# A change to a kernel

A Trainium2 kernel in raw Bass. Each change is traced through the code before it is run; then its result is given, and at the end why.

## The kernel

This version passes the check below.

~~~python
from contextlib import ExitStack
import concourse.bass as bass
from concourse import mybir
F32 = mybir.dt.float32
ACT = mybir.ActivationFunctionType
ALU = mybir.AluOpType
AX_X = mybir.AxisListType.X
P = 128
BLUR = (1, 3, 3, 1)
BLURS = (1, 6, 15, 20, 15, 6, 1)
V_A0, V_B0, V_E1, V_E2, V_D3, V_SB1, V_SB2, NVEC = range(8)
W_S0, W_D3, W_C, W_E2, W_A0, NPV = range(6)
def modulated_conv_kernel(nc, x, cond, weights, biases, mod_w, mod_b, out):
    B, C, L = x.shape
    LAYERS, _, _, K = weights.shape
    STYLE = cond.shape[1]
    PAIRS = B // 2
    SCALE2 = 1.0 / (C * K * K)
    SCALE = float(SCALE2 ** 0.5)
    EPS = 1e-8
    BP = B + 2
    NR, NF, NH = 3, 5, 7
    EDGE = 3
    XW = L + 6
    NO, NE = 259, 260
    NM, NQ = 256, 128
    BASE = 508
    LATE = 4
    NX, NO_T, NW = 4, 7, 3
    ctx = ExitStack()
    with ctx:
        def sb(name, shape, dt=F32):
            return ctx.enter_context(nc.sbuf_tensor(name, shape, dt))
        def ps(name, shape):
            return ctx.enter_context(nc.psum_tensor(name, shape, F32))
        def sem(name):
            return ctx.enter_context(nc.semaphore(name))
        def bufs(make, name, n, *a):
            return [make(f"{name}{s}", *a) for s in range(n)]
        ident = sb("ident", [P, P])
        wn = sb("wn", [C, LAYERS, C, K])
        mwn = sb("mwn", [P, 2, STYLE])
        cn = sb("cn", [B, STYLE])
        bn = sb("bn", [2 * LAYERS, C])
        biases2 = sb("biases2", [P, 2, LAYERS])
        mbias, bias = biases2[:, 0], biases2[:, 1]
        mwT = sb("mwT", [P, LAYERS, C])
        cT = sb("cT", [P, B])
        style = sb("style", [P, LAYERS, B])
        style2 = sb("style2", [P, LAYERS, B])
        wsq = sb("wsq", [C, LAYERS, C, K])
        wsum = sb("wsum", [C, LAYERS, C])
        wsumT = sb("wsumT", [C, LAYERS, C])
        dt_ = sb("dt_", [P, LAYERS, B])
        dq = sb("dq", [P, LAYERS, B])
        dr = sb("dr", [P, LAYERS, B])
        da = sb("da", [P, LAYERS, B])
        dm = sb("dm", [P, LAYERS, B])
        vec = sb("vec", [P, NVEC, BP])
        pvec = sb("pvec", [P, NPV, PAIRS])
        cid2 = sb("cid2", [C, 12, C])
        cid1 = sb("cid1", [C, 8, C])
        coef = sb("coef", [C, len(BLUR), 1])
        prod = sb("prod", [C, K, len(BLUR), C])
        F_st = sb("F_st", [P, NF + 3, C])
        V_st = sb("V_st", [P, K, C])
        G_mv = sb("G_mv", [P, K, C])
        w0T = sb("w0T", [P, K, C])
        w2T = sb("w2T", [P, K, C])
        sqrt_warm = sb("sqrt_warm", [P, 1])
        pe_warm = sb("pe_warm", [P, 256])
        y_st = sb("y_st", [P, 6, C])
        z_st = sb("z_st", [P, 3, P])
        o_st = sb("o_st", [P, 3, C])
        xe = sb("xe", [C, 2, B, 8])
        xse = sb("xse", [C, 2, B, 8])
        x0e = sb("x0e", [P, 2, B, 7])
        ye = sb("ye", [P, 2, B, 6])
        ze = sb("ze", [P, 2, B, 5])
        yc = sb("yc", [P, B])
        zc = sb("zc", [P, B])
        oe = sb("oe", [C, B, 2, EDGE])
        oep = sb("oep", [P, PAIRS, 2, EDGE])
        xin = bufs(sb, "xin", NX, [P, XW])
        w0s = bufs(sb, "w0s", 2, [P, K, C])
        u = bufs(sb, "u", 2, [P, 2, 3, 260])
        uu = bufs(sb, "uu", 2, [P, 2, 2, 2, NQ + 1])
        A_sb = sb("A_sb", [P, K, C])
        R_sb = bufs(sb, "R_sb", 2, [P, NR, C])
        Hw = bufs(sb, "Hw", NW, [P, 2, NH + 7, C])
        t_sb = bufs(sb, "t_sb", 2, [P, 2, NQ])
        s_sb = bufs(sb, "s_sb", 2, [P, 2, NM])
        z_sb = bufs(sb, "z_sb", 2, [P, 2, 2 * NM])
        e_sb = sb("e_sb", [P, 2, NM])
        ot = bufs(sb, "ot", NO_T, [P, L])
        p_m2 = ps("p_m2", [P, 2, 512])
        p_m13 = ps("p_m13", [P, 2, 2, 256])
        p_lo = ps("p_lo", [P, 2, 512])
        p_le = ps("p_le", [P, 2, 512])
        p_R, p_H, p_Ho = p_lo, p_le[:, 0], p_le[:, 1]
        padded = sem("padded")
        warm_made = sem("warm_made")
        zeroed = sem("zeroed")
        ident_made = sem("ident_made")
        w_loaded = sem("w_loaded")
        mw_loaded = sem("mw_loaded")
        cond_loaded = sem("cond_loaded")
        b_loaded = sem("b_loaded")
        e_loaded = sem("e_loaded")
        x_loaded = bufs(sem, "x_loaded", NX)
        put = {n: sem(f"put_{n}") for n in ("styleT", "bias", "w0T", "w2T", "wsumT", "style", "demod",
                                            "GT", "FT", "oT", "x0e", "ye", "ze", "oe", "yc", "zc", "oc")}
        coef_made = sem("coef_made")
        blur_step = sem("blur_step")
        copied = {n: sem(f"copied_{n}") for n in ("styleT", "wsumT", "w0T", "G_mv", "V_st", "F_st", "w2T", "o_st")}
        made = {n: sem(f"made_{n}") for n in ("cid", "bias", "wsum", "style2", "dt", "s0", "e2", "e1", "a0", "vec", "y_st", "z_st",
                                              "zc", "xse", "x0e", "ye", "ze", "yc", "c", "oe", "oep", "F_dup")}
        dve_step = sem("dve_step")
        act_step = sem("act_step")
        sqrt_done = sem("sqrt_done")
        w0s_made = sem("w0s_made")
        lo_done = sem("lo_done")
        le_done = sem("le_done")
        uo_made = sem("uo_made")
        ud_made = sem("ud_made")
        uu_made = sem("uu_made")
        A_made = sem("A_made")
        R_done = sem("R_done")
        R_evac = sem("R_evac")
        H_done = sem("H_done")
        H_evac = sem("H_evac")
        H_added = sem("H_added")
        H_sums1 = sem("H_sums1")
        H_sums = sem("H_sums")
        H_placed = bufs(sem, "H_placed", NW)
        H_crossed = sem("H_crossed")
        m2_done = sem("m2_done")
        m1_done = sem("m1_done")
        mid_done = sem("mid_done")
        m13_done = sem("m13_done")
        t_made = sem("t_made")
        s_made = sem("s_made")
        e_made = sem("e_made")
        z_made = sem("z_made")
        out_made = sem("out_made")
        edge_put = sem("edge_put")
        stored = bufs(sem, "stored", NO_T)
        def wait(eng, s, value):
            if value > 0:
                eng.wait_ge(s, value)
        def placed(p):
            return p // NW + (p % NW > 0)
        def sum_blocks(eng, p):
            eng.wait_ge(H_added, p + 1)
            w = Hw[p % NW]
            eng.tensor_tensor(w[:, 0, 9:6:-1], w[:, 0, 2:7:2], w[:, 0, 1:6:2], ALU.add).then_inc(H_sums1, 1)
            eng.tensor_tensor(w[:, 0, 12:14], w[:, 0, 6:1:-4], w[:, 0, 4::-4], ALU.add).then_inc(H_sums, 1)
            eng.wait_ge(H_sums1, p + 1)
            eng.tensor_tensor(w[:, 0, 10], w[:, 0, 7], w[:, 0, 8], ALU.add).then_inc(H_sums, 1)
            eng.tensor_tensor(w[:, 0, 11], w[:, 0, 9], w[:, 0, 0], ALU.add).then_inc(H_sums, 1)
        def col(v, n):
            return vec[:, v, n:n + 1]
        def pcol(v, p):
            return pvec[:, v, p:p + 1]
        block = ctx.enter_context(nc.Block())
        @block.gpsimd
        def _(pool):
            pool.memset(ident[:], 0.0).then_inc(zeroed, 1)
            pool.wait_ge(zeroed, 1)
            pool.affine_select(out=ident[:], in_=ident[:], compare_op=ALU.not_equal, fill=1.0, base=0,
                               pattern=[[-1, P]], channel_multiplier=1).then_inc(ident_made, 1)
            for t in (z_st, xe, x0e, ye, ze, y_st):
                pool.memset(t[:], 0.0).then_inc(zeroed, 1)
            for j, v in enumerate(BLUR):
                pool.memset(coef[:, j], v / 4).then_inc(coef_made, 1)
            pool.wait_ge(made["e2"], 1)
            pool.wait_ge(w_loaded, 16)
            pool.wait_ge(zeroed, 7)
            pool.wait_ge(coef_made, len(BLUR))
            n = len(BLUR)
            for k in range(K):
                pool.tensor_tensor(prod[:, k], wn[:, 1, :, k].unsqueeze(1).to_broadcast([C, n, C]),
                                   coef[:].to_broadcast([C, n, C]), ALU.mult).then_inc(blur_step, 1)
            for k in range(K):
                pool.wait_ge(blur_step, K + k)
                pool.tensor_tensor(y_st[0:C, k:k + n], y_st[0:C, k:k + n], prod[:, k], ALU.add).then_inc(blur_step, 1)
            pool.wait_ge(blur_step, 2 * K)
            pool.tensor_copy(y_st[C:P, 4:6], y_st[0:C, 2:4]).then_inc(made["y_st"], 1)
            pool.wait_ge(copied["F_st"], 1)
            pool.tensor_copy(F_st[C:P, NF:], F_st[0:C, 0:3]).then_inc(made["F_dup"], 1)
            pool.wait_ge(copied["w2T"], 1)
            for dst, src in ((z_st[C:P, 0, 0:C], w2T[C:P, 0]), (z_st[0:C, 1, 0:C], w2T[0:C, 1]),
                             (z_st[0:C, 1, C:P], w2T[0:C, 0]), (z_st[C:P, 1, 0:C], w2T[C:P, 2]),
                             (z_st[C:P, 1, C:P], w2T[C:P, 1]), (z_st[0:C, 2, C:P], w2T[0:C, 2])):
                pool.tensor_copy(dst, src).then_inc(made["z_st"], 1)
            pool.wait_ge(made["s0"], 1)
            pool.wait_ge(e_loaded, 32)
            for side in range(2):
                pool.tensor_tensor(xse[:, side], xe[:, side],
                                   style[0:C, 0, :].unsqueeze(2).to_broadcast([C, B, 8]), ALU.mult)\
                    .then_inc(made["xse"], 1)
            def put_edges(p):
                pool.wait_ge(made["oep"], 2)
                wait(pool, stored[p % NO_T], 16 * (p // NO_T))
                ends = ot[p % NO_T][:]
                ends = bass.AP(ends.tensor, ends.offset, [list(ends.ap[0]), [L - EDGE, 2], [1, EDGE]])
                pool.tensor_copy(ends, oep[:, p]).then_inc(edge_put, 1)
            sum_blocks(pool, 1)
            for p in range(PAIRS):
                if p + 2 < PAIRS:
                    sum_blocks(pool, p + 2)
                for q in range(LATE) if p == LATE - 1 else (p,) if p >= LATE else ():
                    put_edges(q)
        @block.sync
        def _(sp):
            sp.dma_start(mwn[:], mod_w.rearrange("(t l) c s -> (l c) t s", t=2)).then_inc(mw_loaded, 16)
            sp.dma_start(wn[:], weights.rearrange("l o i k -> o l i k")).then_inc(w_loaded, 16)
            def load(p):
                wait(sp, le_done, p - NX + 1)
                wait(sp, out_made, p - NX + 1)
                sp.dma_start(xin[p % NX][:, 1:1 + L], x[2 * p:2 * p + 2].rearrange("a c l -> (a c) l"))\
                    .then_inc(x_loaded[p % NX], 16)
            def place_H(p):
                w = Hw[p % NW]
                sp.wait_ge(H_sums, 3 * (p + 1))
                sp.wait_ge(H_evac, p + 1)
                sp.dma_start(w[C:P, 1], w[0:C, 0]).then_inc(H_placed[p % NW], 16)
                sp.dma_start(w[0:C, 1], w[C:P, 0]).then_inc(H_placed[p % NW], 16)
            def store(p):
                sp.wait_ge(out_made, p + 1)
                sp.wait_ge(edge_put, p + 1)
                sp.dma_start(out[2 * p:2 * p + 2].rearrange("a c l -> (a c) l"), ot[p % NO_T][:])\
                    .then_inc(stored[p % NO_T], 16)
            sp.wait_ge(padded, NX)
            for p in range(4):
                load(p)
            sp.wait_ge(zeroed, 3)
            sp.dma_start(xe[:, 0, :, 1:8], x[:, :, 0:7].rearrange("b c n -> c b n")).then_inc(e_loaded, 16)
            sp.dma_start(xe[:, 1, :, 0:7], x[:, :, L - 7:L].rearrange("b c n -> c b n")).then_inc(e_loaded, 16)
            place_H(1)
            for p in range(PAIRS):
                if p + 2 < PAIRS:
                    place_H(p + 2)
                if p + 4 < PAIRS:
                    load(p + 4)
                if LATE - 1 <= p < 2 * LATE - 2:
                    store(2 * (p - LATE + 1))
                    sp.wait_ge(H_done, p + 4)
                    store(2 * (p - LATE + 1) + 1)
                if p >= 2 * LATE - 2:
                    store(p)
            for s in range(NO_T):
                sp.wait_ge(stored[s], 16 * len(range(s, PAIRS, NO_T)))
        @block.tensor
        def _(pe):
            def taps_transposed(l, bank, c0):
                for k in range(K):
                    for h in range(2):
                        ins = pe.matmul(bank[h * C:(h + 1) * C, c0 + k * C:c0 + (k + 1) * C],
                                        wn[:, l, :, k], ident[0:C, 0:C], start=True, stop=True)
                return ins
            def blurred_taps(l, bank, cid, n):
                for k in range(K):
                    for h in range(2):
                        b0 = 2 + h - k
                        ins = pe.matmul(bank[h * C:(h + 1) * C, 0:n * C], wn[:, l, :, k],
                                        cid[:, b0:b0 + 2 * n - 1:2, :], start=(k == 0), stop=(k == K - 1),
                                        skip_group_check=True)
                return ins
            b_m13 = [p_m13[:, h].rearrange("p a n -> p (a n)") for h in range(2)]
            pe.wait_ge(warm_made, 1)
            for _ in range(4):
                pe.matmul(p_le[:, 1, 0:256], pe_warm[:, 0:P], pe_warm[:], start=True, stop=True)
            pe.wait_ge(ident_made, 1)
            pe.wait_ge(mw_loaded, 16)
            pe.wait_ge(cond_loaded, 16)
            pe.transpose(p_m2[:, 0, 2 * P:2 * P + B], cn[:], ident[0:B, 0:B])
            for t in range(2):
                ins = pe.transpose(p_m2[:, 0, t * P:(t + 1) * P], mwn[:, t, :], ident[:])
            ins.then_inc(put["styleT"], 1)
            pe.wait_ge(b_loaded, 32)
            for h in range(2):
                ins = pe.matmul(p_le[h * C:(h + 1) * C, 1, 0:2 * LAYERS], bn[:], ident[0:2 * LAYERS, 0:2 * LAYERS],
                                start=True, stop=True)
            ins.then_inc(put["bias"], 1)
            pe.wait_ge(copied["styleT"], 1)
            for l in range(LAYERS):
                for h in range(2):
                    ins = pe.matmul(p_m2[h * C:(h + 1) * C, 1, l * B:(l + 1) * B], mwT[:, l], cT[:],
                                    start=True, stop=True, skip_group_check=True)
            ins.then_inc(put["style"], 1)
            pe.wait_ge(w_loaded, 16)
            taps_transposed(0, b_m13[0], 0).then_inc(put["w0T"], 1)
            pe.wait_ge(made["wsum"], 1)
            for l in range(LAYERS):
                ins = pe.transpose(p_lo[0:C, 0, l * C:(l + 1) * C], wsum[:, l, :], ident[0:C, 0:C])
            ins.then_inc(put["wsumT"], 1)
            for a in range(K):
                for h in range(2):
                    ins = pe.matmul(b_m13[1][h * C:(h + 1) * C, a * C:(a + 1) * C], wn[:, 3, :, K - 1 - a],
                                    ident[0:C, 0:C], start=True, stop=True)
            ins.then_inc(put["GT"], 1)
            pe.wait_ge(copied["wsumT"], 1)
            pe.wait_ge(made["style2"], 1)
            for l in range(LAYERS):
                for h in range(2):
                    ins = pe.matmul(p_m2[h * C:(h + 1) * C, 0, 256 + l * B:256 + (l + 1) * B], wsumT[:, l],
                                    style2[0:C, l, :], start=True, stop=True, skip_group_check=True)
            ins.then_inc(put["demod"], 1)
            def layer0(p, bank, n, first, done):
                for k in range(K):
                    for s in range(2):
                        rows = slice(s * C, (s + 1) * C)
                        for h in range(2):
                            i0 = h * BASE + first + k
                            ins = pe.matmul(bank[h * C:(h + 1) * C, s, 0:n], w0s[p % 2][rows, k, :],
                                            xin[p % NX][rows, i0:i0 + 2 * n - 1:2], start=(k == 0),
                                            stop=(k == K - 1), skip_group_check=True)
                ins.then_inc(done, 1)
            def layer0_odd(p):
                pe.wait_ge(w0s_made, p + 1)
                pe.wait_ge(x_loaded[p % NX], 16 * (p // NX + 1))
                wait(pe, uo_made, p)
                if p > 0:
                    pe.wait_ge(R_evac, 2 * (p + 1))
                wait(pe, e_made, p - 1)
                layer0(p, p_lo, NO, 1, lo_done)
            def layer0_even(p):
                wait(pe, ud_made, p)
                wait(pe, H_evac, min(p + 1, PAIRS))
                wait(pe, H_added, min(p + 1, PAIRS))
                layer0(p, p_le, NE, 0, le_done)
            def compose_R(p):
                pe.wait_ge(A_made, p + 1)
                wait(pe, R_evac, 2 * p)
                pe.wait_ge(uo_made, max(p, 1))
                for b, (even, odd) in enumerate((((slice(0, 3, 2), 0, 2), (slice(1, 2), 0, 1)),
                                                 ((slice(1, 2), 1, 1), (slice(0, 3, 2), 0, 2)),
                                                 ((slice(0, 3, 2), 1, 2), (slice(1, 3), 1, 2)))):
                    for s in range(2):
                        rows = slice(s * C, (s + 1) * C)
                        for h, (blocks, to, n) in enumerate((even, odd)):
                            ins = pe.matmul(p_R[h * C:(h + 1) * C, s, to * C:(to + n) * C], V_st[rows, K - 1 - b, :],
                                            A_sb[rows, blocks, :], start=(b == 0),
                                            stop=(b == K - 1), skip_group_check=True)
                ins.then_inc(R_done, 1)
            def compose_H(p):
                wait(pe, H_evac, p)
                wait(pe, H_added, p)
                pe.wait_ge(R_evac, 2 * (p + 1))
                pe.wait_ge(ud_made, max(p, 1))
                def part(bank, row, s, f, a, n, to, **k):
                    rows = slice(row * C, (row + 1) * C)
                    return pe.matmul(bank[s * C:(s + 1) * C, to * C:(to + n) * C], F_st[rows, f, :],
                                     R_sb[s][rows, a:a + n].rearrange("p a c -> p (a c)"), skip_group_check=True, **k)
                for c in range(NF):
                    for s in range(2):
                        part(p_H, 0, s, c, 0, 2 if c < 3 else 3, c, start=(c == 0), stop=(c == NF - 1))
                        if c < NF - 1:
                            part(p_Ho, 1, s, c, 0, 2, c + 1, start=(c == 0), stop=False)
                if p == 0:
                    pe.wait_ge(made["F_dup"], 1)
                for c in range(3):
                    for s in range(2):
                        ins = part(p_Ho, 1, s, NF + c, 2, 1, c + 2, start=False, stop=(c == 2))
                ins.then_inc(H_done, 1)
            def tap(p, h, s, blk):
                return Hw[p % NW][h * C:(h + 1) * C, 0 if h == s else 1, blk, :]
            def product(p, bank, j, blocks):
                for k, blk in enumerate(blocks):
                    for s in range(2):
                        for h in range(2):
                            ins = pe.matmul(bank(h)[s * C:(s + 1) * C], tap(p, h, s, blk),
                                            u[p % 2][h * C:(h + 1) * C, s, j, k:k + NM], start=(k == 0),
                                            stop=(k == len(blocks) - 1), skip_group_check=True)
                return ins
            def part(p, bank, blocks, moving):
                for k, blk in enumerate(blocks):
                    for s in range(2):
                        for h in range(2):
                            ins = pe.matmul(bank(h)[s * C:(s + 1) * C], tap(p, h, s, blk),
                                            moving(slice(h * C, (h + 1) * C), s, k), start=(k == 0),
                                            stop=(k == len(blocks) - 1), skip_group_check=True)
                return ins
            def product_2(p):
                if p == 0:
                    pe.wait_ge(H_crossed, 2)
                else:
                    pe.wait_ge(H_placed[p % NW], 32 * placed(p))
                pe.wait_ge(uo_made, p + 1)
                wait(pe, s_made, p)
                w, ww = u[p % 2], uu[p % 2]
                part(p, lambda h: p_m2[:, h, 0:NQ], (10, 11),
                     lambda rows, s, k: w[rows, s, 1, 2 * k + 1:2 * k + 2 * NQ:2])
                pe.wait_ge(uu_made, 2 * (p + 1))
                part(p, lambda h: p_m2[:, h, NQ:2 * NQ], (7, 9), lambda rows, s, k: ww[rows, s, 1, 0, k:k + NQ])
                part(p, lambda h: p_m2[:, h, 2 * NQ:3 * NQ], (8, 0), lambda rows, s, k: ww[rows, s, 1, 1, k:k + NQ])\
                    .then_inc(m2_done, 1)
            def product_1(p):
                if p < PAIRS - 1:
                    wait(pe, z_made, 2 * p)
                bank = p_m13[:, :, 0] if p < PAIRS - 1 else p_le
                ww = uu[p % 2]
                part(p, lambda h: bank[:, h, 0:NQ], (6, 2), lambda rows, s, k: ww[rows, s, 0, 0, k:k + NQ])
                part(p, lambda h: bank[:, h, NQ:2 * NQ], (4, 0), lambda rows, s, k: ww[rows, s, 0, 1, k:k + NQ])\
                    .then_inc(m1_done, 1)
            def product_1_mid(p):
                pe.wait_ge(ud_made, p + 1)
                pe.wait_ge(uo_made, min(p + 2, PAIRS))
                pe.wait_ge(R_evac, 2 * min(p + 3, PAIRS))
                wait(pe, e_made, p)
                w = u[p % 2]
                part(p, lambda h: p_lo[:, h, 2 * NQ:3 * NQ], (12, 13),
                     lambda rows, s, k: w[rows, s, 0, 2 * k + 1:2 * k + 2 * NQ:2]).then_inc(mid_done, 1)
            def product_3(p):
                wait(pe, z_made, 2 * p)
                product(p, lambda h: p_m13[:, h, 1, 0:NM], 2, (5, 3, 1)).then_inc(m13_done, 1)
            layer0_odd(0)
            layer0(0, p_le, NE, 0, le_done)
            pe.wait_ge(copied["V_st"], 1)
            compose_R(0)
            pe.wait_ge(made["cid"], 1)
            pe.wait_ge(made["dt"], 1)
            blurred_taps(1, p_m2[:, 1], cid2, NF).then_inc(put["FT"], 1)
            taps_transposed(2, b_m13[0], 256).then_inc(put["w2T"], 1)
            pe.wait_ge(made["vec"], 1)
            for k in range(K):
                for h in range(2):
                    ins = pe.matmul(p_m2[h * C:(h + 1) * C, 0, 0:B], wn[:, 1, :, k], vec[0:C, V_B0, 0:B],
                                    start=(k == 0), stop=(k == K - 1), skip_group_check=True)
            ins.then_inc(put["yc"], 1)
            pe.wait_ge(copied["F_st"], 1)
            compose_H(0)
            compose_R(1)
            blurred_taps(3, b_m13[1], cid1, 3).then_inc(put["oT"], 1)
            pe.wait_ge(made["z_st"], 6)
            pe.wait_ge(made["yc"], 1)
            pe.wait_ge(copied["w2T"], 1)
            for k in range(3):
                ins = pe.matmul(p_m13[:, 0, 0, 0:B], z_st[:, k, :], yc[:], start=(k == 0), stop=(k == 2))
            ins.then_inc(put["zc"], 1)
            compose_H(1)
            pe.wait_ge(made["zc"], 1)
            pe.wait_ge(copied["o_st"], 1)
            for k in range(3):
                for h in range(2):
                    ins = pe.matmul(p_m13[h * C:(h + 1) * C, 1, 0, 0:B], o_st[:, k, :], zc[:], start=(k == 0),
                                    stop=(k == 2), skip_group_check=True)
            ins.then_inc(put["oc"], 1)
            p_e = p_m2[:, 0]
            def edge_x0():
                pe.wait_ge(made["xse"], 2)
                pe.wait_ge(zeroed, 7)
                for k in range(K):
                    for side in range(2):
                        ins = pe.matmul(p_e[side * C:(side + 1) * C, 0:B * 6], w0T[0:C, k, :],
                                        xse[:, side, :, k:k + 6], start=(k == 0), stop=(k == K - 1),
                                        skip_group_check=True)
                ins.then_inc(put["x0e"], 1)
            def edge_y():
                pe.wait_ge(made["x0e"], 1)
                pe.wait_ge(made["y_st"], 1)
                for k, rows in ((0, P), (2, C)):
                    c = 4 - 2 * k
                    ins = pe.matmul(p_e[:, 0:2 * B * 5], y_st[0:rows, c:c + 2, :].rearrange("p a c -> p (a c)"),
                                    x0e[0:rows, :, :, k:k + 5], start=(k == 0), stop=(k == 2))
                ins.then_inc(put["ye"], 1)
            def edge_z():
                pe.wait_ge(made["ye"], 1)
                for k in range(3):
                    ins = pe.matmul(p_e[:, 0:2 * B * 4], z_st[:, k, :], ye[:, :, :, k:k + 4],
                                    start=(k == 0), stop=(k == 2))
                ins.then_inc(put["ze"], 1)
            def edge_out():
                pe.wait_ge(made["ze"], 1)
                for k in range(3):
                    for side in range(2):
                        ins = pe.matmul(p_e[side * C:(side + 1) * C, 0:B * EDGE], o_st[:, k, :],
                                        ze[:, side, :, k:k + EDGE], start=(k == 0), stop=(k == 2),
                                        skip_group_check=True)
                ins.then_inc(put["oe"], 1)
            for p in range(PAIRS):
                if p + 1 < PAIRS:
                    layer0_odd(p + 1)
                    layer0_even(p + 1)
                if p == 1:
                    pe.wait_ge(made["x0e"], 1)
                if p == 2:
                    pe.wait_ge(made["ze"], 1)
                if p == 3:
                    pe.wait_ge(made["oe"], 1)
                if p + 2 < PAIRS:
                    compose_R(p + 2)
                product_2(p)
                if p == 0:
                    pe.wait_ge(made["c"], 2)
                product_1(p)
                if p + 2 < PAIRS:
                    compose_H(p + 2)
                if p < 3:
                    pe.wait_ge(s_made, p + 1)
                if p == 0:
                    edge_x0()
                if p == 1:
                    edge_y()
                if p == 2:
                    edge_out()
                product_1_mid(p)
                product_3(p)
                if p == 1:
                    edge_z()
        @block.scalar
        def _(act):
            def copy(o, a, signal=act_step):
                act.activation(o, a, ACT.Copy).then_inc(signal, 1)
            act.dma_start(cn[:], cond).then_inc(cond_loaded, 16)
            act.dma_start(bn[0:LAYERS], mod_b).then_inc(b_loaded, 16)
            act.dma_start(bn[LAYERS:2 * LAYERS], biases).then_inc(b_loaded, 16)
            act.wait_ge(padded, 1)
            act.activation(sqrt_warm[:], xin[0][:, 0:1], ACT.Sqrt)
            act.wait_ge(put["styleT"], 1)
            copy(cT[:], p_m2[:, 0, 2 * P:2 * P + B])
            copy(mwT[:], p_m2[:, 0, 0:2 * P].rearrange("p (l c) -> p l c", c=C), copied["styleT"])
            act.wait_ge(put["w0T"], 1)
            copy(w0T[:], p_m13[:, 0, 0, 0:3 * C].rearrange("p (k c) -> p k c", c=C), copied["w0T"])
            act.wait_ge(w_loaded, 16)
            V = wn[:, 2].rearrange("o i k -> o k i")
            copy(V_st[0:C], V)
            copy(V_st[C:P], V, copied["V_st"])
            act.wait_ge(put["wsumT"], 1)
            copy(wsumT[:], p_lo[0:C, 0, 0:LAYERS * C].rearrange("p (l c) -> p l c", c=C), copied["wsumT"])
            def scale_w0(p):
                wait(act, le_done, p - 1)
                act.activation(w0s[p % 2][:], w0T[:], ACT.Copy, scale=pcol(W_S0, p)).then_inc(w0s_made, 1)
            def make_A(p):
                wait(act, R_done, p)
                act.activation(A_sb[:, 0:K], G_mv[:], ACT.Copy, scale=pcol(W_E2, p)).then_inc(A_made, 1)
            def evac_R(p):
                act.wait_ge(R_done, p + 1)
                wait(act, H_done, p)
                for s in range(2):
                    act.activation(R_sb[s][:], p_R[:, s, 0:NR * C].rearrange("p (a c) -> p a c", c=C),
                                   ACT.Copy, scale=col(V_E1, p * 2 + s)).then_inc(R_evac, 1)
            def evac_odd(p):
                act.wait_ge(lo_done, p + 1)
                wait(act, m13_done, p - 1)
                act.activation(u[p % 2][:, :, 1, 0:NO], p_lo[:, :, 0:NO], ACT.Copy).then_inc(uo_made, 1)
            def evac_H(p):
                act.wait_ge(H_done, p + 1)
                wait(act, m13_done, p - NW + 1)
                wait(act, H_placed[p % NW], 32 * placed(p - NW))
                act.activation(Hw[p % NW][:, 0, 0:NH], p_H[:, 0:NH * C].rearrange("p (a c) -> p a c", c=C), ACT.Copy,
                               scale=pcol(W_A0, p)).then_inc(H_evac, 1)
            def scale_2(p):
                act.wait_ge(m2_done, p + 1)
                wait(act, s_made, p - 1)
                act.activation(t_sb[p % 2][:], p_m2[:, :, 0:NQ], ACT.Identity, bias=pcol(W_C, p))\
                   .then_inc(t_made, 1)
            act.wait_ge(copied["w0T"], 1)
            act.wait_ge(made["s0"], 1)
            scale_w0(0)
            act.wait_ge(put["GT"], 1)
            copy(G_mv[:], p_m13[:, 1, 0, 0:K * C].rearrange("p (a c) -> p a c", c=C), copied["G_mv"])
            act.wait_ge(made["dt"], 1)
            act.activation(dq[:], dt_[:], ACT.Sqrt).then_inc(sqrt_done, 1)
            evac_odd(0)
            act.wait_ge(made["e2"], 1)
            act.wait_ge(copied["G_mv"], 1)
            act.wait_ge(padded, NX + 2)
            make_A(0)
            act.wait_ge(made["e1"], 1)
            evac_R(0)
            act.wait_ge(put["FT"], 1)
            act.activation(F_st[:, 0:NF], p_m2[:, 1, 0:NF * C].rearrange("p (a c) -> p a c", c=C), ACT.Copy,
                           scale=1.0 / 32).then_inc(copied["F_st"], 1)
            make_A(1)
            act.wait_ge(put["w2T"], 1)
            copy(w2T[:], p_m13[:, 0, 1, 0:3 * C].rearrange("p (k c) -> p k c", c=C), copied["w2T"])
            scale_w0(1)
            act.wait_ge(made["a0"], 1)
            evac_H(0)
            evac_R(1)
            act.wait_ge(H_sums, 3)
            act.activation(Hw[0][0:C, 1], Hw[0][C:P, 0], ACT.Copy).then_inc(H_crossed, 1)
            make_A(2)
            act.wait_ge(put["oT"], 1)
            act.activation(o_st[:], p_m13[:, 1, 0, 0:3 * C].rearrange("p (a c) -> p a c", c=C), ACT.Copy,
                           scale=0.125).then_inc(copied["o_st"], 1)
            evac_H(1)
            for p in range(PAIRS):
                if p + 1 < PAIRS:
                    evac_odd(p + 1)
                if p + 2 < PAIRS:
                    scale_w0(p + 2)
                if p == 0:
                    act.wait_ge(made["c"], 2)
                scale_2(p)
                if p + 2 < PAIRS:
                    evac_R(p + 2)
                if p + 3 < PAIRS:
                    make_A(p + 3)
                if p + 2 < PAIRS:
                    evac_H(p + 2)
        @block.vector
        def _(dve):
            n_step = [0]
            last = [None]
            def step(ins, name=None):
                if name:
                    ins.then_inc(made[name], 1)
                    last[0] = (made[name], 1)
                else:
                    n_step[0] += 1
                    ins.then_inc(dve_step, 1)
                    last[0] = (dve_step, n_step[0])
            def then():
                dve.wait_ge(*last[0])
            def tt(o, a, b, op, name=None):
                step(dve.tensor_tensor(o, a, b, op), name)
            def ts(o, a, s1, s2=None, op0=ALU.mult, op1=ALU.bypass, name=None):
                if s2 is None:
                    step(dve.tensor_scalar(o, a, s1, None, op0), name)
                else:
                    step(dve.tensor_scalar(o, a, s1, s2, op0, op1), name)
            def stt(o, a, s1, b, op0, op1, name=None):
                step(dve.scalar_tensor_tensor(out=o, in0=a, scalar=s1, in1=b, op0=op0, op1=op1), name)
            dve.memset(pe_warm[:], 0.0).then_inc(warm_made, 1)
            for b in range(NX):
                dve.memset(xin[b][:, 0:1], 0.0)
                dve.memset(xin[b][:, 1 + L:XW], 0.0).then_inc(padded, 1)
            for t in (vec, A_sb):
                dve.memset(t[:], 0.0).then_inc(padded, 1)
            for t in (cid2, cid1):
                dve.memset(t[:], 0.0).then_inc(padded, 1)
            dve.wait_ge(ident_made, 1)
            dve.wait_ge(padded, NX + 4)
            for cid, coefs in ((cid2, BLURS), (cid1, BLUR)):
                for j, v in enumerate(coefs):
                    ts(cid[:, 2 + j], ident[0:C, 0:C], float(v),
                       name="cid" if cid is cid1 and j == len(coefs) - 1 else None)
            dve.wait_ge(w_loaded, 16)
            tt(wsq[:], wn[:], wn[:], ALU.mult)
            then()
            step(dve.tensor_reduce(wsum[:], wsq[:], AX_X, ALU.add), "wsum")
            dve.wait_ge(put["bias"], 1)
            ts(biases2[:].rearrange("p j l -> p (j l)"), p_le[:, 1, 0:2 * LAYERS], 1.0, name="bias")
            dve.wait_ge(put["style"], 1)
            dve.wait_ge(made["bias"], 1)
            dve.wait_ge(padded, NX + 1)
            tt(style[:], p_m2[:, 1, 0:LAYERS * B].rearrange("p (l b) -> p l b", b=B),
               mbias.unsqueeze(2).to_broadcast([P, LAYERS, B]), ALU.add)
            then()
            tt(style2[:], style[:], style[:], ALU.mult, "style2")
            ts(pvec[0:C, W_S0], style[0:C, 0, 0:B:2], 1.0)
            ts(pvec[C:P, W_S0], style[C:P, 0, 1:B:2], 1.0, name="s0")
            def make_diffs(p):
                dve.wait_ge(le_done, p + 1)
                dve.wait_ge(uo_made, p + 1)
                wait(dve, m13_done, p - 1)
                even = p_le[:, :, 0:NO]
                even = bass.AP(even.tensor, even.offset, [list(even.ap[0]), list(even.ap[1]), [1, 2], [1, NO]])
                dve.tensor_tensor(u[p % 2][:, :, 0:3:2, 0:NO], even,
                                  u[p % 2][:, :, 1, 0:NO].unsqueeze(2).to_broadcast([P, 2, 2, NO]), ALU.subtract)\
                   .then_inc(ud_made, 1)
            def sum_taps(p):
                dve.wait_ge(H_evac, p + 1)
                w = Hw[p % NW]
                dve.scalar_tensor_tensor(out=w[:, 0, 1:6], in0=p_Ho[:, C:6 * C].rearrange("p (a c) -> p a c", c=C),
                                         scalar=pcol(W_A0, p), in1=w[:, 0, 1:6], op0=ALU.mult, op1=ALU.add)\
                   .then_inc(H_added, 1)
            def make_uu(p):
                dve.wait_ge(uo_made, p + 1)
                dve.wait_ge(ud_made, p + 1)
                wait(dve, m13_done, p - 1)
                for s in range(2):
                    even = u[p % 2][:, s, 0:2, 0:NO:2]
                    even = bass.AP(even.tensor, even.offset, [list(even.ap[0]), list(even.ap[1]), [2, 2], [2, NQ + 1]])
                    dve.tensor_tensor(uu[p % 2][:, s], even,
                                      u[p % 2][:, s, 0:2, 1:NO:2].unsqueeze(2).to_broadcast([P, 2, 2, NQ + 1]),
                                      ALU.subtract).then_inc(uu_made, 1)
            def add_parts(p):
                dve.wait_ge(t_made, p + 1)
                wait(dve, z_made, 2 * (p - 1))
                dve.tensor_tensor(s_sb[p % 2][:].rearrange("p h (b j) -> p h b j", b=2),
                                  p_m2[:, :, NQ:3 * NQ].rearrange("p h (b j) -> p h b j", b=2),
                                  t_sb[p % 2][:].unsqueeze(2).to_broadcast([P, 2, 2, NQ]), ALU.add).then_inc(s_made, 1)
            def add_mid(p):
                dve.wait_ge(mid_done, p + 1)
                dve.wait_ge(s_made, p + 1)
                wait(dve, z_made, 2 * p)
                dve.tensor_tensor(e_sb[:].rearrange("p h (b j) -> p h b j", b=2),
                                  p_lo[:, :, 2 * NQ:3 * NQ].unsqueeze(2).to_broadcast([P, 2, 2, NQ]),
                                  s_sb[p % 2][:].rearrange("p h (b j) -> p h b j", b=2), ALU.add).then_inc(e_made, 1)
            def finish(p):
                def parity(a, part, add):
                    to = z_sb[p % 2][:, :, a::2].rearrange("p h (j b) -> p h b j", b=2)
                    dve.tensor_tensor(to, part, add[:].rearrange("p h (b j) -> p h b j", b=2), ALU.add)\
                       .then_inc(z_made, 1)
                last = p == PAIRS - 1
                if last:
                    dve.wait_ge(m1_done, p + 1)
                else:
                    dve.wait_ge(m13_done, p + 1)
                dve.wait_ge(e_made, p + 1)
                wait(dve, out_made, p - 1)
                even = p_le[:, :, 0:NM] if last else p_m13[:, :, 0]
                parity(0, even.rearrange("p h (b j) -> p h b j", b=2), e_sb)
                if last:
                    dve.wait_ge(m13_done, p + 1)
                parity(1, p_m13[:, :, 1].rearrange("p h (j b) -> p h b j", b=2), s_sb[p % 2])
            def add_x(p):
                dve.wait_ge(z_made, 2 * (p + 1))
                wait(dve, stored[p % NO_T], 16 * (p // NO_T))
                n = (L - 2 * EDGE) // 2
                z = z_sb[p % 2][:]
                z = bass.AP(z.tensor, z.offset, [list(z.ap[0]), [2 * NM + EDGE + n - (EDGE + BASE), 2], [1, n]])
                dve.scalar_tensor_tensor(out=ot[p % NO_T][:, EDGE:L - EDGE].rearrange("p (h n) -> p h n", h=2), in0=z,
                                         scalar=pcol(W_D3, p),
                                         in1=xin[p % NX][:, EDGE + 1:L - EDGE + 1].rearrange("p (h n) -> p h n", h=2),
                                         op0=ALU.mult, op1=ALU.add).then_inc(out_made, 1)
            dve.wait_ge(put["demod"], 1)
            ts(dt_[:], p_m2[:, 0, 256:256 + LAYERS * B].rearrange("p (l b) -> p l b", b=B), SCALE2, EPS,
               ALU.mult, ALU.add, "dt")
            dve.wait_ge(sqrt_done, 1)
            def demodulation(l0, l1):
                of = slice(l0, l1)
                step(dve.reciprocal(dr[:, of], dq[:, of]))
                then()
                tt(da[:, of], dr[:, of], dt_[:, of], ALU.mult)
                then()
                stt(da[:, of], da[:, of], -0.5 * SCALE, dr[:, of], ALU.mult, ALU.mult)
                then()
                stt(dm[:, of], da[:, of], 1.5 * SCALE, dr[:, of], ALU.add, ALU.mult)
                then()
            halves = [(slice(s * C, (s + 1) * C), slice(s, B, 2)) for s in range(2)]
            demodulation(2, 3)
            for s, (rows, of) in enumerate(halves):
                tt(pvec[rows, W_E2], style[rows, 3, of], dm[rows, 2, of], ALU.mult, "e2" if s else None)
            tt(vec[:, V_E1, 0:B], style[:, 2, :], style[:, 1, :], ALU.mult, "e1")
            demodulation(0, 2)
            for s, (rows, of) in enumerate(halves):
                tt(pvec[rows, W_A0], dm[rows, 1, of], dm[rows, 0, of], ALU.mult, "a0" if s else None)
            ts(vec[:, V_B0, 0:B], dm[:, 1, :], bias[:, 0:1], name="vec")
            make_diffs(0)
            make_uu(0)
            demodulation(3, 4)
            tt(vec[:, V_E2, 0:B], style[:, 3, :], dm[:, 2, :], ALU.mult)
            tt(vec[:, V_A0, 0:B], dm[:, 1, :], dm[:, 0, :], ALU.mult)
            ts(vec[:, V_D3, 0:B], dm[:, 3, :], 1.0)
            for rows, of in halves:
                ts(pvec[rows, W_D3], dm[rows, 3, of], 1.0)
                stt(pvec[rows, W_C], dt_[rows, 3, of], 1.0 / SCALE2, dm[rows, 3, of], ALU.mult, ALU.mult)
            ts(vec[:, V_SB1, 0:B], style[:, 2, :], bias[:, 1:2])
            ts(vec[:, V_SB2, 0:B], style[:, 3, :], bias[:, 2:3])
            then()
            dve.wait_ge(put["yc"], 1)
            tt(yc[:], p_m2[:, 0, 0:B], vec[:, V_E1, 0:B], ALU.mult)
            then()
            stt(yc[:], vec[:, V_SB1, 0:B], 2.0, yc[:], ALU.mult, ALU.add, "yc")
            sum_taps(0)
            sum_blocks(dve, 0)
            dve.wait_ge(H_sums, 3)
            dve.tensor_scalar(Hw[0][C:P, 1], Hw[0][0:C, 0], 1.0, None, ALU.mult).then_inc(H_crossed, 1)
            dve.wait_ge(put["zc"], 1)
            tt(zc[:], p_m13[:, 0, 0, 0:B], vec[:, V_E2, 0:B], ALU.mult)
            then()
            tt(zc[:], zc[:], vec[:, V_SB2, 0:B], ALU.add, "zc")
            sum_taps(1)
            dve.wait_ge(put["oc"], 1)
            for s, (rows, of) in enumerate(halves):
                stt(pvec[rows, W_C], pvec[rows, W_C], bias[rows, 3:4], p_m13[rows, 1, 0, of], ALU.mult, ALU.add, "c")
            dve.wait_ge(zeroed, 7)
            def bc(v, rows, width):
                return vec[rows, v, 0:B].unsqueeze(2).to_broadcast([rows.stop - rows.start, B, width])
            lo, all_ = slice(0, C), slice(0, P)
            def edge(dst, src, rows, width, scale, offset, name, times=1.0):
                d = [dst[:, side, :, 1 - side:1 - side + width] for side in range(2)]
                for side in range(2):
                    tt(d[side], src(side, width), bc(scale, rows, width), ALU.mult)
                then()
                for side in range(2):
                    stt(d[side], bc(offset, rows, width), times, d[side], ALU.mult, ALU.add,
                        name if side and name else None)
            def one_after_the_other(side, width):
                return p_m2[:, 0, side * B * width:(side + 1) * B * width].rearrange("p (b n) -> p b n", n=width)
            def one_below_the_other(side, width):
                return p_m2[side * C:(side + 1) * C, 0, 0:B * width].rearrange("p (b n) -> p b n", n=width)
            def edge_x0():
                dve.wait_ge(put["x0e"], 1)
                edge(x0e[0:C], one_below_the_other, lo, 6, V_A0, V_B0, None)
                then()
                ts(x0e[C:P, :, :, 0:6], x0e[0:C, :, :, 1:7], 1.0, name="x0e")
            def edge_y():
                dve.wait_ge(put["ye"], 1)
                edge(ye, one_after_the_other, all_, 5, V_E1, V_SB1, None, 2.0)
                then()
                stt(ye[0:C, 0, :, 1], vec[0:C, V_SB1, 0:B], -0.25, ye[0:C, 0, :, 1], ALU.mult, ALU.add)
                stt(ye[C:P, 1, :, 4], vec[C:P, V_SB1, 0:B], -0.25, ye[C:P, 1, :, 4], ALU.mult, ALU.add, "ye")
            def edge_z():
                dve.wait_ge(put["ze"], 1)
                edge(ze, one_after_the_other, all_, 4, V_E2, V_SB2, "ze")
            def edge_out():
                dve.wait_ge(put["oe"], 1)
                for op in range(3):
                    for side in range(2):
                        d = oe[:, :, side, :]
                        if op == 0:
                            tt(d, one_below_the_other(side, EDGE), bc(V_D3, lo, EDGE), ALU.mult)
                        elif op == 1:
                            ts(d, d, bias[0:C, 3:4], op0=ALU.add)
                        else:
                            first = 4 if side else 1
                            tt(d, d, xe[:, side, :, first:first + EDGE], ALU.add, "oe" if side else None)
                    then()
                for s in range(2):
                    ts(oep[s * C:(s + 1) * C], oe[:, s:B:2], 1.0, name="oep")
            for p in range(PAIRS):
                if p + 1 < PAIRS:
                    make_diffs(p + 1)
                if p + 1 < PAIRS:
                    make_uu(p + 1)
                add_parts(p)
                if p == 0:
                    edge_x0()
                if p == 1:
                    edge_y()
                if p == 2:
                    edge_out()
                add_mid(p)
                if p + 2 < PAIRS:
                    sum_taps(p + 2)
                finish(p)
                add_x(p)
                if p == 1:
                    edge_z()
_INS = ["x", "cond_512", "L0_cond_weights", "L0_cond_biases", "L0_cond_mod_w", "L0_cond_mod_b"]
def kernel(**inputs):
    import numpy as _np
    import concourse.bacc as _bacc
    from concourse import mybir as _mybir
    from concourse.bass_utils import run_bass_kernel_spmd as _run
    nc = _bacc.Bacc("TRN2", target_bir_lowering=False, num_devices=1)
    arrays, args = {}, []
    for name in _INS:
        a = _np.ascontiguousarray(inputs[name])
        arrays[f"in_{name}_dram"] = a
        args.append(nc.dram_tensor(f"in_{name}_dram", a.shape, _mybir.dt.from_np(a.dtype), kind="ExternalInput").ap())
    shape = inputs["x"].shape
    args.append(nc.dram_tensor("out_0_dram", shape, _mybir.dt.float32, kind="ExternalOutput").ap())
    modulated_conv_kernel(nc, *args)
    r = _run(nc, [arrays], core_ids=[0])
    return r.results[0]["out_0_dram"]
~~~

## The check

Each version is built for the chip and then run in the instruction-level simulator with its race detector on. The run must end, and the outputs must be finite and agree with the reference within bounds. A version can fail by a data race, a semaphore race, a deadlock, NaN or inf, wrong values, a read of memory that it has not written, or a refusal by the build. The simulator fills memory that was never written with NaN and refuses most reads of bytes that still belong to an earlier tile. The race detector takes semaphore waits and drains, with what follows from them, as order. Queue order serves between TensorE's matmuls and transposes, except in the row-tile case below; on another engine it does not order a compute instruction's write after an earlier compute instruction's read, whatever the distance. It also counts as data races, when nothing orders them, two engines on one PSUM bank and 32-partition quadrant, reads included; two matmuls from different row tiles of one tiling mode into one bank and quadrant; and two Pool instructions in which different Q7 cores both read or both write the same 16 partitions, the cores being counted from each operand's start partition. A wait on an engine's compute instruction covers its earlier compute instructions. Most reads of SBUF or PSUM bytes last written under another tensor's name are refused, padding included.

## Change 1, to the kernel above

~~~diff
--- before.py
+++ after.py
@@ -132,7 +132,7 @@
         H_added = sem("H_added")
         H_sums1 = sem("H_sums1")
         H_sums = sem("H_sums")
-        H_placed = bufs(sem, "H_placed", NW)
+        H_placed = sem("H_placed")
         H_crossed = sem("H_crossed")
         m2_done = sem("m2_done")
         m1_done = sem("m1_done")
@@ -148,8 +148,6 @@
         def wait(eng, s, value):
             if value > 0:
                 eng.wait_ge(s, value)
-        def placed(p):
-            return p // NW + (p % NW > 0)
         def sum_blocks(eng, p):
             eng.wait_ge(H_added, p + 1)
             w = Hw[p % NW]
@@ -205,10 +203,15 @@
                 ends = ot[p % NO_T][:]
                 ends = bass.AP(ends.tensor, ends.offset, [list(ends.ap[0]), [L - EDGE, 2], [1, EDGE]])
                 pool.tensor_copy(ends, oep[:, p]).then_inc(edge_put, 1)
-            sum_blocks(pool, 1)
-            for p in range(PAIRS):
+            def place_H(p):
+                w = Hw[p % NW]
+                pool.wait_ge(H_sums, 3 * (p + 1))
+                pool.tensor_copy(w[C:P, 1], w[0:C, 0]).then_inc(H_placed, 1)
+                pool.tensor_copy(w[0:C, 1], w[C:P, 0]).then_inc(H_placed, 1)
+            for p in range(-1, PAIRS):
                 if p + 2 < PAIRS:
                     sum_blocks(pool, p + 2)
+                    place_H(p + 2)
                 for q in range(LATE) if p == LATE - 1 else (p,) if p >= LATE else ():
                     put_edges(q)
         @block.sync
@@ -220,12 +223,6 @@
                 wait(sp, out_made, p - NX + 1)
                 sp.dma_start(xin[p % NX][:, 1:1 + L], x[2 * p:2 * p + 2].rearrange("a c l -> (a c) l"))\
                     .then_inc(x_loaded[p % NX], 16)
-            def place_H(p):
-                w = Hw[p % NW]
-                sp.wait_ge(H_sums, 3 * (p + 1))
-                sp.wait_ge(H_evac, p + 1)
-                sp.dma_start(w[C:P, 1], w[0:C, 0]).then_inc(H_placed[p % NW], 16)
-                sp.dma_start(w[0:C, 1], w[C:P, 0]).then_inc(H_placed[p % NW], 16)
             def store(p):
                 sp.wait_ge(out_made, p + 1)
                 sp.wait_ge(edge_put, p + 1)
@@ -237,10 +234,7 @@
             sp.wait_ge(zeroed, 3)
             sp.dma_start(xe[:, 0, :, 1:8], x[:, :, 0:7].rearrange("b c n -> c b n")).then_inc(e_loaded, 16)
             sp.dma_start(xe[:, 1, :, 0:7], x[:, :, L - 7:L].rearrange("b c n -> c b n")).then_inc(e_loaded, 16)
-            place_H(1)
             for p in range(PAIRS):
-                if p + 2 < PAIRS:
-                    place_H(p + 2)
                 if p + 4 < PAIRS:
                     load(p + 4)
                 if LATE - 1 <= p < 2 * LATE - 2:
@@ -386,7 +380,7 @@
                 if p == 0:
                     pe.wait_ge(H_crossed, 2)
                 else:
-                    pe.wait_ge(H_placed[p % NW], 32 * placed(p))
+                    pe.wait_ge(H_placed, 2 * p)
                 pe.wait_ge(uo_made, p + 1)
                 wait(pe, s_made, p)
                 w, ww = u[p % 2], uu[p % 2]
@@ -399,10 +393,10 @@
             def product_1(p):
                 if p < PAIRS - 1:
                     wait(pe, z_made, 2 * p)
-                bank = p_m13[:, :, 0] if p < PAIRS - 1 else p_le
+                bank = p_m13[:, :, 0] if p < PAIRS - 1 else p_le[:, :, 0:NM]
                 ww = uu[p % 2]
-                part(p, lambda h: bank[:, h, 0:NQ], (6, 2), lambda rows, s, k: ww[rows, s, 0, 0, k:k + NQ])
-                part(p, lambda h: bank[:, h, NQ:2 * NQ], (4, 0), lambda rows, s, k: ww[rows, s, 0, 1, k:k + NQ])\
+                part(p, lambda h: bank[:, h, 0::2], (6, 2), lambda rows, s, k: ww[rows, s, 0, 0, k:k + NQ])
+                part(p, lambda h: bank[:, h, 1::2], (4, 0), lambda rows, s, k: ww[rows, s, 0, 1, k:k + NQ])\
                     .then_inc(m1_done, 1)
             def product_1_mid(p):
                 pe.wait_ge(ud_made, p + 1)
@@ -548,7 +542,7 @@
             def evac_H(p):
                 act.wait_ge(H_done, p + 1)
                 wait(act, m13_done, p - NW + 1)
-                wait(act, H_placed[p % NW], 32 * placed(p - NW))
+                wait(act, H_placed, 2 * (p - NW))
                 act.activation(Hw[p % NW][:, 0, 0:NH], p_H[:, 0:NH * C].rearrange("p (a c) -> p a c", c=C), ACT.Copy,
                                scale=pcol(W_A0, p)).then_inc(H_evac, 1)
             def scale_2(p):
@@ -594,9 +588,9 @@
                     scale_w0(p + 2)
                 if p == 0:
                     act.wait_ge(made["c"], 2)
-                scale_2(p)
                 if p + 2 < PAIRS:
                     evac_R(p + 2)
+                scale_2(p)
                 if p + 3 < PAIRS:
                     make_A(p + 3)
                 if p + 2 < PAIRS:
@@ -681,21 +675,19 @@
             def add_parts(p):
                 dve.wait_ge(t_made, p + 1)
                 wait(dve, z_made, 2 * (p - 1))
-                dve.tensor_tensor(s_sb[p % 2][:].rearrange("p h (b j) -> p h b j", b=2),
+                dve.tensor_tensor(s_sb[p % 2][:].rearrange("p h (j b) -> p h b j", b=2),
                                   p_m2[:, :, NQ:3 * NQ].rearrange("p h (b j) -> p h b j", b=2),
                                   t_sb[p % 2][:].unsqueeze(2).to_broadcast([P, 2, 2, NQ]), ALU.add).then_inc(s_made, 1)
             def add_mid(p):
                 dve.wait_ge(mid_done, p + 1)
                 dve.wait_ge(s_made, p + 1)
                 wait(dve, z_made, 2 * p)
-                dve.tensor_tensor(e_sb[:].rearrange("p h (b j) -> p h b j", b=2),
+                dve.tensor_tensor(e_sb[:].rearrange("p h (j b) -> p h b j", b=2),
                                   p_lo[:, :, 2 * NQ:3 * NQ].unsqueeze(2).to_broadcast([P, 2, 2, NQ]),
-                                  s_sb[p % 2][:].rearrange("p h (b j) -> p h b j", b=2), ALU.add).then_inc(e_made, 1)
+                                  s_sb[p % 2][:].rearrange("p h (j b) -> p h b j", b=2), ALU.add).then_inc(e_made, 1)
             def finish(p):
                 def parity(a, part, add):
-                    to = z_sb[p % 2][:, :, a::2].rearrange("p h (j b) -> p h b j", b=2)
-                    dve.tensor_tensor(to, part, add[:].rearrange("p h (b j) -> p h b j", b=2), ALU.add)\
-                       .then_inc(z_made, 1)
+                    dve.tensor_tensor(z_sb[p % 2][:, :, a::2], part, add[:], ALU.add).then_inc(z_made, 1)
                 last = p == PAIRS - 1
                 if last:
                     dve.wait_ge(m1_done, p + 1)
@@ -704,10 +696,10 @@
                 dve.wait_ge(e_made, p + 1)
                 wait(dve, out_made, p - 1)
                 even = p_le[:, :, 0:NM] if last else p_m13[:, :, 0]
-                parity(0, even.rearrange("p h (b j) -> p h b j", b=2), e_sb)
+                parity(0, even, e_sb)
                 if last:
                     dve.wait_ge(m13_done, p + 1)
-                parity(1, p_m13[:, :, 1].rearrange("p h (j b) -> p h b j", b=2), s_sb[p % 2])
+                parity(1, p_m13[:, :, 1], s_sb[p % 2])
             def add_x(p):
                 dve.wait_ge(z_made, 2 * (p + 1))
                 wait(dve, stored[p % NO_T], 16 * (p // NO_T))
~~~

### Trace

1. Hunks in order.
- `H_placed` becomes one semaphore; `placed()` is removed.
- Pool: new `place_H(p)` waits `H_sums >= 3*(p+1)`, then makes two cross-half `tensor_copy`s of `Hw[p % NW]`, slot 0 to slot 1, +1 each on `H_placed`. The loop starts at p = -1.
- SP: `place_H`, its DMAs and its waits on `H_sums` and `H_evac` are removed.
- PE `product_2`: waits `H_placed >= 2*p`.
- PE `product_1`: its two `part` calls write `bank[:, h, 0::2]` and `bank[:, h, 1::2]`; the last pair's bank is `p_le[:, :, 0:NM]`.
- ACT `evac_H`: waits `H_placed >= 2*(p-NW)`; `evac_R(p+2)` moves ahead of `scale_2(p)`.
- DVE: `s_sb` and `e_sb` take layout `(j b)`; `parity` drops its rearranges.

2. Shapes. `(a c) l` and `C:P` as the upper half give C = 64. `n = (L-6)//2` and BASE = 508 fit L = 1024 (n = 509). The value of B is left out; PAIRS stays a symbol.

3. Counts on `H_placed`. Pool runs `place_H(1)`, `place_H(2)`, up to `place_H(PAIRS-1)`, so after `place_H(q)` the value is 2q. `product_2(1)` waits 2, `product_2(3)` waits 6, the last waits 2(PAIRS-1), the final value. `evac_H(3)` waits 0: slot 0 was filled by the `H_crossed` copies, covered by `m13_done >= 1`. `evac_H(4)` waits 2, that is `place_H(1)`, the previous reader of `Hw[1]`. All increments come from Pool, and a wait on an engine's compute instruction covers its earlier compute instructions. The counts match.

4. The dropped `H_evac` wait. Does the Pool copy read `w[:, 0, 0:NH]` before ACT writes it? `sum_blocks` starts with `eng.wait_ge(H_added, p + 1)`, and `sum_taps(p)` raises `H_added` only after `dve.wait_ge(H_evac, p + 1)`. That chain orders it. Blocks 7 to 9 are covered by `H_sums1`, which precedes two of the three `H_sums` increments, and `place_H` waits for all three. The first 3 counts come from DVE's `sum_blocks(dve, 0)`, while Pool's for p = 1 follow `H_added >= 2`, raised by `sum_taps(1)` after `dve.wait_ge(H_sums, 3)`. No mixing of increments occurs.

5. Slot 1 overwrite. `place_H(4)` writes `Hw[1][:, 1]`, read by pair 1's products. It follows `H_added >= 5`, hence `evac_H(4)`, which waits `m13_done >= 2`, raised by `product_3(1)`, the last PE reader. Closed by that wait.

6. The two Pool copies as neighbours. Copy A reads partitions 0 to 63 and writes 64 to 127; copy B reads 64 to 127 and writes 0 to 63. Counting cores from each operand's start, A's cores 0 to 3 read 0 to 63 and write 64 to 127, and B's cores 0 to 3 read 64 to 127 and write 0 to 63. The reads are disjoint, the writes are disjoint, and written bytes (slot 1) differ from read bytes (slot 0). The pair itself raises nothing.

7. Next neighbour: `sum_blocks(pool, q+1)` after `place_H(q)`. In `sum_blocks` the operands start at partition 0, so cores 4 to 7 read and write partitions 64 to 127, whereas B reads them with cores 0 to 3 and A writes them with cores 0 to 3. Under the check's rule that is a race unless ordered. `sum_blocks(pool, 2)` waits only `H_added >= 3`. Does that follow `place_H(1)`? `sum_taps(2)` follows `H_evac >= 3`, `evac_H(2)`, `H_done >= 3`, `compose_H(2)`. On PE, trip 0 runs `product_2(0)` (waiting `H_crossed`, not `H_placed`), `product_1(0)`, then `compose_H(2)`; `evac_H(2)` waits `H_placed >= -2`, nothing. No wait on `H_placed` lies in that chain. For q = 2, `H_added >= 4` follows `compose_H(3)` after `product_2(1)`, which covers only `place_H(1)`, not `place_H(2)`. The Trainium skill, "GPSIMD Engine Reference", warns that consecutive Pool instructions are no barrier between the Q7 cores.

8. Test of step 7 against the setup code. The tensors differ: `Hw[1]` against `Hw[2]`. The passing Pool stream has `tensor_copy(y_st[C:P, 4:6], y_st[0:C, 2:4])`, then after a wait on `copied["F_st"]` only, `F_st[C:P, NF:]` from `F_st[0:C]`: same cores, same partitions. The `z_st` copies mix starts: `z_st[0:C, 1, 0:C]` from `w2T[0:C, 1]` and `w2T[C:P, ...]` to `z_st[C:P]`, each partition range always served by the same core numbers. So these do not settle whether the rule applies across different tensors. `put_edges` (start 0, 128 partitions) and `sum_blocks` share the core map. The rule as printed names partitions only; the pair `place_H(1)` and `sum_blocks(pool, 2)` is a possible race, dependent on whether byte overlap is also needed. One unordered mixed pair does exist in the passing code: `z_st[C:P]` writes by cores 0 to 3, then `sum_blocks(pool, 1)` writing 64 to 127 by cores 4 to 7; `H_added >= 2` follows `compose_H(1)`, after `pe.wait_ge(made["z_st"], 6)`, so it is in fact ordered. On the same tensor: `place_H(q)` reads after `H_sums`, ordered; `sum_blocks(q+3)` follows `evac_H(q+3)`, waiting `H_placed >= 2q`, ordered. `sum_taps(q)` and `evac_H` are other engines. Same-byte pairs are all closed.

9. Strided PSUM output. First `part`: k = 0 start, k = 1 accumulate on even columns; the second then starts on odd columns. The Trainium skill, "PSUM — Partial Sum Buffer", says a start clears bits, not data, over bank and quadrant, and a strided output sets bits only on its own columns. The even group is finished before the odd group starts, so sums survive. Banks stay by h, the row tile. Shape 128 columns against moving `k:k + NQ`: equal.

10. Layouts. Old element (b, j) went to `z[a::2]` index 2j+b. New `p_m13[:, :, 0]` holds part b at 2j+b; `e_sb` and `s_sb` are written at 2j+b; `p_m13[:, :, 1]` was already read as `(j b)`. All operands are [P, 2, 256] and agree.

11. ACT reorder. `evac_R(p+2)` needs `R_done >= p+3` and `H_done >= p+2`; `compose_R(p+2)` precedes `product_2(p)` on PE and needs `A_made`, from the earlier trip. No cycle. New overlap: ACT reads `p_lo` earlier; DVE's `add_mid(p-1)` reads `p_lo[:, :, 256:384]`, same banks. Previously `scale_2(p)` waited `s_made >= p-1` and `m2_done >= p+1`; `product_2(p)` waits `s_made >= p`, covering `add_parts(p-1)` only, and `add_mid(p-1)` comes later on DVE. What orders `add_mid(p-1)`? `layer0_odd(p+1)` waits `e_made >= p`, before `compose_R(p+2)`, so `R_done` carries it. Closed.

12. Deadlock through Pool: `place_H(q)` needs only Pool's own sums and the first 3 counts from DVE; `put_edges` follow as before. SP lost waits that, with the `place_H` DMAs removed, only throttled loads and stores, which keep their own waits. Nothing cycles.

13. Weighing. Counts, layouts, PSUM groups and the ACT reorder close. The open item is steps 7 and 8: `place_H(1)` reads and writes partitions 64 to 127 with cores 0 to 3, unordered against `sum_blocks(pool, 2)` using cores 4 to 7, on different tensors. The passing code has `xse` products after the `z_st` copies with only outside waits, on partitions 0 to 63 with the same cores, so it gives no counterexample. A data race normally needs shared memory, and no shared bytes are unordered; the riskiest same-byte access, the cross-core copy of `w[C:P, 0]`, is closed by `pool.wait_ge(H_sums, 3 * (p + 1))`. The forecast is a pass, with the Pool core rule as the main risk.

Verdict before the run: it passes the check (chance of passing: 62 in 100).

### Result

The version failed with a data race.

~~~text
RaceCondition: Serialization hazard (Pool instruction with Q7 core 0 reading SBUF partitions 64-79 then Pool instruction with Q7 core 4 reading SBUF partitions 64-79): the earlier instruction is Pool instruction #39 and engine Pool is only synchronized with Pool instructions through #37 when the current instruction issues; two Q7 cores both reading, or both writing, the same 16 SBUF partitions at the same time can corrupt data and hang the Pool engine (seen on trn2 hardware). Make the Pool engine wait for the earlier instruction's completion before it issues the current one.
Earlier instruction:
I-103 :  PL TensorCopy out=[dt.float32@Hw1_set+896:[[1792, 64], [1, 896]]] in=[dt.float32@Hw1_set+114688:[[1792, 64], [1, 896]]]  update:S[H_placed]++1
Current instruction:
I-105 :  PL TensorTensor wait:S[H_added]>=3 out=[dt.float32@Hw2_set+576:[[1792, 128], [-64, 3], [1, 64]]] in=[dt.float32@Hw2_set+128:[[1792, 128], [128, 3], [1, 64]], dt.float32@Hw2_set+64:[[1792, 128], [128, 3], [1, 64]]] op=AluOpType.add  update:S[H_sums1]++1
~~~

## Trying a fix

Step 7 names this fault. Instruction #39 is copy B of `place_H(1)`, core 0 reading 64-79 of `Hw1`; `sum_blocks(pool, 2)` reads 64-79 of `Hw2` with core 4. Pool is synchronized only through #37. Pool must wait for both copies inside `place_H`, which also protects `put_edges`.

~~~diff
--- before.py
+++ after.py
@@ -209,4 +209,5 @@
                 pool.tensor_copy(w[C:P, 1], w[0:C, 0]).then_inc(H_placed, 1)
                 pool.tensor_copy(w[0:C, 1], w[C:P, 0]).then_inc(H_placed, 1)
+                pool.wait_ge(H_placed, 2 * p)
             for p in range(-1, PAIRS):
                 if p + 2 < PAIRS:
~~~

After `place_H(p)`, starting at p = 1, `H_placed` reaches exactly 2p, so the wait can be met by Pool's own two copies and orders every later Pool instruction after them. `place_H(p)` itself follows `H_sums`, which covers earlier sums and edge copies. No cycle is added. The remaining risk is a fault hidden behind the first, in the strided PSUM writes or the ACT reorder; both close when recounted, so a pass is likely. Chance of passing: 88 in 100.

The patched version passed the check.

The run confirms that waiting for both copies clears the reported pair and that no second fault was hidden; the patched version was not run on a chip. It cures the fault and keeps the whole change. Pool gives up the overlap of these copies with its next instruction. No run removed the order ahead of `put_edges` alone, so the need for it there is not proven.

## Why change 1 failed

The rule that decides comes from the check: two Pool instructions in which different Q7 cores both read, or both write, the same 16 partitions must be ordered. Shared bytes are not required. Before the change these copies were SP DMAs, and Pool's loop held only `sum_blocks` and `put_edges`, which share one core map. Harm on a chip rests on the message, which reports corruption and hangs seen on trn2; no chip run is shown.

The trace in hindsight. Step 7 found the exact pair and wrote "Under the check's rule that is a race unless ordered", then found no order for it. That was the failure, certain as soon as Pool's loop goes from trip p = -1 to trip p = 0.

Step 8 weakened it to "a possible race, dependent on whether byte overlap is also needed", and step 13 dismissed it with "A data race normally needs shared memory". That was assumed without checking. The check's wording names cores and partitions and counts two reads, which byte overlap would never make a race.

Step 8 also announced "One unordered mixed pair does exist in the passing code" and then found it ordered through `pe.wait_ge(made["z_st"], 6)`. That pair was therefore no evidence against the rule, and step 7 stood. No step compared the core map of `place_H` with that of the `put_edges` copy that follows it on later trips, likely a second such pair; no run tested it alone. The semaphore counts of steps 3 to 5 hold.

To carry over. When a change adds or moves a Pool instruction, or drops a wait between two, and any of their operands starts at a partition other than 0, map cores to partitions for each operand. Wherever different cores both read or both write one 16-partition group, the later instruction must be ordered after the earlier one's completion, by a wait in Pool on it or on a later Pool compute instruction, by an explicit drain of Pool, or by a chain of waits through other engines. Under this check, different tensors do not excuse the pair.
